# A change to a kernel

A Trainium2 kernel in Tile for eight cores. Each change is traced through the code before it is run; then its result is given, and at the end why.

## The inputs

From the reference program:

~~~python
kernel_name = 'mk_recurrent_d1_jaxref_r8_e8dd9a'
~~~

The reference program's inputs, by name, type and shape, before any split over the cores:

~~~text
L0_attn_x: bfloat16 [2, 2048, 128]
L0_attn_time_decay: bfloat16 [16, 1]
L0_attn_time_first: bfloat16 [16, 1]
L0_attn_time_mix: bfloat16 [1, 1, 128]
L0_attn_Wk: bfloat16 [128, 128]
L0_attn_Wv: bfloat16 [128, 128]
L0_attn_Wr: bfloat16 [128, 128]
L0_attn_Wo: bfloat16 [128, 128]
L0_ffn_Wg: bfloat16 [128, 8]
L0_ffn_bg: bfloat16 [8]
L0_ffn_W1: bfloat16 [8, 128, 512]
L0_ffn_b1: bfloat16 [8, 512]
L0_ffn_W2: bfloat16 [8, 512, 128]
L0_ffn_b2: bfloat16 [8, 128]
~~~

## The kernel

This version passes the check below.

~~~python
import functools
import concourse.bass as bass
from concourse import mybir
from concourse.libnrt import (
    PhysicalAddress,
    get_dma_mask_from_physical,
    logical_to_physical_core_id,
)
from concourse.masks import make_identity
BF = mybir.dt.bfloat16
F16 = mybir.dt.float16
F32 = mybir.dt.float32
U32 = mybir.dt.uint32
POOL = mybir.EngineType.Pool
SP = mybir.EngineType.SP
AF = mybir.ActivationFunctionType
OP = mybir.AluOpType
AX = mybir.AxisListType
NT = 512
CAP = 104
STEP = CAP + 1
def input_shard_spec():
    return {}
@functools.cache
def phys_of(parity):
    return [logical_to_physical_core_id(lg, parity, trn_type="TRN2") for lg in range(128)]
def route(arm, rank):
    base = arm.logical - arm.logical % 8
    dst = phys_of(arm.node_id_4 & 1)[base + rank]
    pa = PhysicalAddress.from_phys(dst)
    return pa.pnc, pa.rid, get_dma_mask_from_physical(arm.pa.phys, dst)
def arriving(arm, senders):
    base = arm.logical - arm.logical % 8
    phys = phys_of(arm.node_id_4 & 1)
    return sum(
        bin(get_dma_mask_from_physical(phys[base + r], arm.pa.phys)).count("1")
        for r in senders
    )
def kernel(tc, ins, outs):
    ctx = [
        tc.sbuf_pool(name="sb", bufs=1),
        tc.sbuf_pool(name="wk", bufs=2),
        tc.psum_pool(name="ps", bufs=1),
        tc.tile_pool(name="dr", bufs=1, space=bass.MemoryType.DRAM),
        tc.manual_schedule(),
    ]
    sb, wk, ps, dr, _ = (c.__enter__() for c in ctx)
    Kernel(tc, ins, outs[0], sb, wk, ps, dr).run()
    for c in reversed(ctx):
        c.__exit__(None, None, None)
def flat(ap):
    return ap.rearrange("p a b -> p (a b)")
IOK = dict(allow_small_or_imprecise_dtypes=True)
B48 = [128, 4, 8]
class Kernel:
    def __init__(self, tc, ins, out, sb, wk, ps, dr):
        self.tc, self.ins, self.out, self.sb, self.wk, self.ps, self.dr = tc, ins, out, sb, wk, ps, dr
        self.nc = tc.nc
    def T(self, name, shape, dt=BF):
        return self.sb.tile(shape, dt, name=name)
    def bank(self, name, tag, shape, dt=F32):
        return self.ps.tile(shape, dt, name=name, tag=tag, bufs={"tr": 2, "sm": 1, "big": 5}[tag])
    def run(self):
        tc, nc, ins, T = self.tc, self.nc, self.ins, self.T
        V, A, G = nc.vector, nc.scalar, nc.gpsimd
        x = ins["L0_attn_x"]
        td, tf, tmix = (ins["L0_attn_time_" + n] for n in ("decay", "first", "mix"))
        Wg, bg, W1, b1, W2, b2 = (ins["L0_ffn_" + n] for n in ("Wg", "bg", "W1", "b1", "W2", "b2"))
        self.every = T("every", [128, 7, 4, 128])
        self.mine = T("mine", [128, 4, 128])
        self.carry = T("carry", [128, 2, 3], F32)
        self.edge = T("edge", [128, 2, 3], F32)
        self.zero1 = T("zero1", [128, 1], F32)
        self.xt = T("xt", [128, 5, 128])
        self.wg = T("wg", [128, 8])
        self.bgb = T("bgb", [128, 8])
        self.small = T("small", [128, 3])
        self.wall = T("wall", [128, 4, 128])
        self.w1 = T("w1", [128, 8, 512])
        self.w2 = T("w2", [128, 8, 4, 128])
        self.b1b = T("b1b", [128, 128])
        self.b2r = T("b2r", [128, 4, 128])
        self.onesb = T("onesb", [128, 512])
        self.oh = T("oh", [128, 128])
        self.cst = T("cst", [128, 2], F32)
        self.dp3 = T("dp3", [128, 3], F32)
        self.sdum = T("sdum", [128, 1], F32)
        self.ident = T("ident", [128, 128])
        xt, wall, small, ident = self.xt, self.wall, self.small, self.ident
        G.memset(self.carry[:], 0.0)
        G.memset(self.zero1[:], 0.0)
        V.memset(self.onesb[:].bitcast(U32), 0x3F803F80)
        V.memset(xt[:, 4, :].bitcast(U32), 0)
        V.memset(self.cst[:, 0:1], 1e-5)
        V.memset(self.cst[:, 1:2], 60.0)
        V.memset(self.b1b[:].bitcast(U32), 0)
        V.memset(self.oh[:].bitcast(U32), 0)
        V.memset(flat(self.b2r[:]).bitcast(U32), 0)
        V.memset(self.dp3[:, 0:1], 1.0)
        A.activation(self.sdum[:], self.cst[:, 1:2], AF.Sqrt)
        for arm in tc.SwitchCoreId([SP], n=256):
            me = arm.logical % 8
            b, c = me // 4, me % 4
            nc.sync.dma_start(
                out=xt[:, 0:4, :],
                in_=x[b, c * NT : (c + 1) * NT, :].rearrange("(p j) d -> p j d", p=128),
            )
            nc.sync.dma_start(out=self.wg[:], in_=Wg[:, :])
            if c:
                nc.sync.dma_start(out=xt[0:1, 4, :], in_=x[b, c * NT - 1 : c * NT, :])
        wn = ["L0_attn_" + n for n in ("Wk", "Wv", "Wr", "Wo")]
        for i in range(3):
            nc.sync.dma_start(out=wall[:, i, :], in_=ins[wn[i]][:, :])
        A.dma_start(out=self.bgb[:], in_=bg[:].unsqueeze(0).broadcast_to([128, 8]))
        make_identity(nc, ident[:])
        self.rev = T("rev", B48, F32)
        G.iota(self.rev[:], [[0, 4], [-1, 8]], base=8, channel_multiplier=0, **IOK)
        G.dma_start(out=small[:, 2:3], in_=tmix[0, 0, :].unsqueeze(1))
        G.dma_start(out=small[:, 0:1], in_=td[:, :].unsqueeze(1).broadcast_to([16, 8, 1]))
        G.dma_start(out=small[:, 1:2], in_=tf[:, :].unsqueeze(1).broadcast_to([16, 8, 1]))
        nc.sync.dma_start(out=self.w1[:, 0:4], in_=W1[0:4].rearrange("e d h -> d e h"))
        nc.sync.dma_start(
            out=self.b1b[:, 0:32].rearrange("p (e c) -> p e c", c=4),
            in_=b1[:, :].rearrange("e (p c) -> p e c", p=128),
        )
        nc.sync.dma_start(out=self.w2[:, 0:4], in_=W2[0:4].rearrange("e (p c) d -> p e c d", p=128))
        nc.sync.dma_start(out=self.w1[:, 4:8], in_=W1[4:8].rearrange("e d h -> d e h"))
        with tc.collective(
            replica_groups=[list(range(8))], shared_outs=[self.every[:], self.carry[:]], sems=4
        ) as cc:
            self.cc = cc
            self.main()
        o = self.out.rearrange("b (c p j) d -> p (b c) j d", p=128, j=4)
        for arm in tc.SwitchCoreId([SP], n=256):
            if arm.logical % 8 == 0:
                halves = (slice(0, 2), slice(2, 4))
                for hs in halves:
                    nc.sync.dma_start(out=o[:, 0, hs], in_=self.mine[:, hs])
                for hs in halves:
                    nc.sync.dma_start(out=o[:, 1:, hs], in_=self.every[:, :, hs])
    def dummy(self, n, cols=512):
        p = self.bank("dum", "big", [128, 512])
        for _ in range(n):
            self.nc.tensor.matmul(p[:, 0:cols], self.onesb[:, 0:128], self.onesb[:, 0:cols])
    def send_edge(self, i):
        cc = self.cc
        for arm in self.tc.SwitchCoreId([POOL], n=256):
            me = arm.logical % 8
            g, c = me // 4 * 4, me % 4
            for dist in range(1, 4):
                to = (c + dist) % 4
                pnc, rid, mask = route(arm, g + to)
                cc.remote_dma(
                    self.carry[:, i, dist - 1 : dist],
                    self.edge[:, i, dist - 1 : dist] if to > c else self.zero1[:],
                    remote_sem=cc.sems[i],
                    pid=pnc,
                    routing_id=rid,
                    dma_engine_mask=mask,
                )
            cc.wait_inc(
                cc.sems[i],
                arriving(arm, [g + (c + d) % 4 for d in range(1, 4)]),
                acquire=[self.carry[:, i, :]],
            )
    def main(self):
        tc, nc, T, bank, dummy, cc = self.tc, self.nc, self.T, self.bank, self.dummy, self.cc
        V, A, G, PE = nc.vector, nc.scalar, nc.gpsimd, nc.tensor
        xt, wg, bgb, small, wall, b1b, b2r, onesb = (
            getattr(self, n) for n in "xt wg bgb small wall b1b b2r onesb".split()
        )
        ident, cst, sdum, dp3, edge, carry = (getattr(self, n) for n in "ident cst sdum dp3 edge carry".split())
        oh = self.oh[:, 0:32].rearrange("p (a b) -> p a b", b=8)
        lt = T("lt", [128, 128])
        smf = T("smf", [128, 5], F32)
        etf, tm, tm1, D1 = (smf[:, i : i + 1] for i in range(1, 5))
        self.iota = iota = T("iota", [128, 8, CAP], F16)
        rev = self.rev
        self.est = est = T("est", B48, F32)
        self.pcol = T("pcol", [128, 8], F32)
        tio = T("tio", [128, 48], F32)
        Dab = T("Dab", [128, 48], F32)
        dpow = T("dpow", [128, NT], F32)
        S = T("S", [128, 2, 1 + NT])
        V.memset(S[:, :, 0:1], 0.0)
        dummy(4)
        xTp = bank("xTp", "tr", [128, 4, 128], BF)
        xT = T("xT", [128, 4, 128])
        for j in range(4):
            PE.transpose(xTp[:, j, :], xt[:, j, :], ident[:])
        csp = bank("csp", "tr", [128, 8])
        PE.matmul(csp[:], onesb[:, 0:128], wg[:])
        dummy(2)
        wA = T("wA", [128, 3, 128])
        wB = T("wB", [128, 3, 128])
        st = T("st", [128, 5, 6], F32)
        mv = T("mv", [128, 5, 2], F32)
        def stats(j):
            V.bn_stats(st[:, j, :], xt[:, j, :])
        def aggr(j):
            V.bn_aggr(mv[:, j, :], st[:, j, :])
        for h in (0, 2):
            A.copy(flat(xT[:, h : h + 2, :]), flat(xTp[:, h : h + 2, :]))
        G.affine_select(
            lt[:],
            onesb[:, 0:128],
            pattern=[[1, 128]],
            compare_op=OP.is_gt,
            fill=0.0,
            base=0,
            channel_multiplier=-1,
        )
        G.tensor_copy(tm, small[:, 2:3])
        G.tensor_scalar(tm1, small[:, 2:3], -1.0, 1.0, OP.mult, OP.add)
        G.iota(iota[:], [[STEP, 8], [1, CAP]], base=0, channel_multiplier=0, **IOK)
        G.iota(est[:], [[0, 4], [STEP, 8]], base=0, channel_multiplier=0, **IOK)
        for j in range(5):
            stats(j)
        for j in range(5):
            aggr(j)
        std = T("std", [128, 5], F32)
        rstd = T("rstd", [128, 5], F32)
        A.activation(std[:], mv[:, :, 1], AF.Sqrt, bias=cst[:, 0:1])
        nmr = T("nmr", [128, 2], F32)
        G.tensor_scalar(nmr[:], mv[:, 3:5, 0], -1.0, 0.0, OP.mult, OP.add)
        t0 = T("t0", B48, F32)
        t1 = T("t1", B48, F32)
        gp = bank("gp", "sm", B48)
        for j in range(4):
            PE.matmul(gp[:, j, :], xT[:, j, :], wg[:])
        gm = T("gm", B48, F32)
        V.tensor_tensor(
            gm[:], csp[:].unsqueeze(1).broadcast_to(B48), mv[:, 0:4, 0].unsqueeze(2).broadcast_to(B48), OP.mult
        )
        V.tensor_tensor(gm[:], gp[:], gm[:], OP.subtract)
        V.tensor_tensor(
            t0[:], bgb[:].unsqueeze(1).broadcast_to(B48), std[:, 0:4].unsqueeze(2).broadcast_to(B48), OP.mult
        )
        V.reciprocal(rstd[:], std[:])
        A.activation(sdum[:], cst[:, 0:1], AF.Exp)
        self.xn = xn = T("xn", [128, 5, 128])
        def norm(j):
            V.tensor_scalar(xn[:, j, :], xt[:, j, :], mv[:, j, 0:1], rstd[:, j : j + 1], OP.subtract, OP.mult)
        G.tensor_tensor(nmr[:], nmr[:], rstd[:, 3:5], OP.mult)
        for j in (3, 4):
            G.tensor_scalar(xn[:, j, :], xt[:, j, :], rstd[:, j : j + 1], nmr[:, j - 3 : j - 2], OP.mult, OP.add)
        wT = bank("wT", "tr", [128, 512], BF)
        for i in range(3):
            PE.transpose(wT[:, i * 128 : (i + 1) * 128], wall[:, i, :], ident[:])
        dummy(2)
        A.activation(smf[:, 0:2], small[:, 0:2], AF.Exp)
        A.activation(flat(wA[:, 0:2, :]), wT[:, 0:256], AF.Copy, scale=tm)
        A.activation(flat(wB[:, 0:2, :]), wT[:, 0:256], AF.Copy, scale=tm1)
        mx = T("mx", [128, 4], F32)
        V.tensor_tensor(t1[:], gm[:], t0[:], OP.add)
        norm(0)
        V.tensor_reduce(mx[:], t1[:], AX.X, OP.max)
        norm(1)
        V.tensor_tensor(t1[:], t1[:], mx[:].unsqueeze(2).broadcast_to(B48), OP.is_equal)
        norm(2)
        V.tensor_tensor(t1[:], t1[:], rev[:], OP.mult)
        V.tensor_reduce(mx[:], t1[:], AX.X, OP.max)
        V.tensor_tensor(oh, t1[:], mx[:].unsqueeze(2).broadcast_to(B48), OP.is_equal)
        G.iota(tio[:, 0:16], [[-32, 16]], base=0, channel_multiplier=0, **IOK)
        G.iota(tio[:, 16:48], [[-1, 32]], base=0, channel_multiplier=0, **IOK)
        G.iota(self.pcol[:], [[STEP, 8]], base=0, channel_multiplier=1, **IOK)
        xnTp = bank("xnTp", "tr", [128, 5, 128], BF)
        for j in range(5):
            PE.transpose(xnTp[:, j, :], xn[:, j, :], ident[:])
            if j < 4:
                dummy(2, 128)
        xnT = T("xnT", [128, 1 + NT])
        for h in range(2):
            A.copy(
                xnT[:, 1 + 256 * h : 257 + 256 * h].rearrange("d (p j) -> d j p", j=4),
                xnTp[:, 0:4, 64 * h : 64 * h + 64],
            )
            if h == 0:
                A.copy(xnT[:, 0:1], xnTp[:, 4, 0:1])
        A.activation(D1, smf[:, 0:1], AF.Exp, scale=-1.0)
        rk = bank("rk", "sm", [128, 4, 8])
        PE.matmul(flat(rk[:]), lt[:], flat(oh), start=True, stop=False)
        for j in range(3):
            PE.matmul(
                rk[:, j + 1 : 4, :],
                onesb[:, 0:128],
                oh[:, j : j + 1, :].broadcast_to([128, 3 - j, 8]),
                start=False,
                stop=j == 2,
            )
        slot = T("slot", [128, 4], F32)
        V.scalar_tensor_tensor(t1[:], rk[:], float(CAP), est[:], OP.min, OP.add)
        ov = T("ov", B48)
        V.scalar_tensor_tensor(ov[:], rk[:], float(CAP), oh, OP.is_ge, OP.mult)
        V.tensor_tensor(t1[:], t1[:], oh, OP.mult)
        V.tensor_reduce(slot[:], t1[:], AX.X, OP.add)
        P = T("P", [128, 4, 8 * CAP])
        s2 = T("s2", [128, 2, 4], F16)
        sr = T("sr", [128, 2, NT], F16)
        drow = self.dr.tile([2, NT], F16, name="drow")
        for v in range(2):
            G.tensor_scalar(s2[:, v, :], slot[:], 1.0, float(-STEP * v), OP.mult, OP.add)
        nc.sync.dma_start(out=drow[:].rearrange("v (p j) -> p v j", j=4), in_=s2[:])
        nc.sync.dma_start(out=wall[:, 3, :], in_=self.ins["L0_attn_Wo"][:, :])
        W2 = self.ins["L0_ffn_W2"].rearrange("e (p c) d -> p e c d", p=128)
        nc.sync.dma_start(out=self.w2[:, 4:6], in_=W2[:, 4:6])
        nc.sync.dma_start(
            out=flat(sr[0:CAP]),
            in_=drow[:].rearrange("v t -> (v t)").unsqueeze(0).broadcast_to([CAP, 2 * NT]),
        )
        nc.sync.dma_start(out=self.w2[:, 6:8], in_=W2[:, 6:8])
        for j in range(4):
            nc.sync.dma_start(out=b2r[8 * j : 8 * j + 8, j, :], in_=self.ins["L0_ffn_b2"][:, :])
        for j in range(4):
            self.onehot_slots(V, P, slot, j)
        tot = bank("tot", "big", [128, 8])
        most = T("most", [128, 1], mybir.dt.int32)
        dummy(3, 128)
        kvr = [None] * 3
        def project(i):
            p = bank("kvr%d" % i, "tr" if i == 1 else "big", [128, NT])
            PE.matmul(p[:], wA[:, i, :], xnT[:, 1:], start=True, stop=False)
            PE.matmul(p[:], wB[:, i, :], xnT[:, 0:NT], start=False, stop=True)
            kvr[i] = p
        khs = [bank("kh%d" % h, "big", [128, 256]) for h in range(2)]
        for h in range(2):
            PE.matmul(khs[h][:], wA[:, 0, :], xnT[:, 1 + 256 * h : 257 + 256 * h], start=True, stop=False)
            PE.matmul(khs[h][:], wB[:, 0, :], xnT[:, 256 * h : 256 * h + 256], start=False, stop=True)
        for j in range(4):
            PE.matmul(tot[:], onesb[:, 0:128], oh[:, j, :], start=j == 0, stop=j == 3)
        V.tensor_reduce(most[:], tot[:], AX.X, OP.max)
        xgp = [bank("xgp%d" % h, "big", [128, 4 * CAP]) for h in range(2)]
        project(1)
        kt = T("kt", [128, 2, 256], F32)
        self.bm = bm = T("bm", [128, 128])
        kk = T("kk", [128, 2, NT], F32)
        er = T("er", [128, 128, 4], F32)
        for h in range(2):
            A.activation(kt[:, h, :], khs[h][:], AF.Relu, bias=cst[:, 1:2], scale=-1.0)
        for h in range(2):
            A.activation(kk[:, 1, 256 * h : 256 * h + 256], kt[:, h, :], AF.Exp, bias=cst[:, 1:2], scale=-1.0)
        A.activation(Dab[:], tio[:], AF.Exp, scale=smf[:, 0:1])
        A.activation(dp3[:, 1:2], smf[:, 0:1], AF.Exp, scale=-512.0)
        A.activation(dp3[:, 2:3], smf[:, 0:1], AF.Exp, scale=-1024.0)
        b1T = bank("b1T", "sm", [128, 128], BF)
        PE.transpose(b1T[:], b1b[:], ident[:])
        A.copy(bm[:], b1T[:])
        self.gather(P, xgp)
        xg = T("xg", [128, 8, CAP])
        hps = [None] * 8
        hT = [None] * 8
        self.bias(hps, 0)
        self.bias(hps, 1)
        ohTp = bank("ohTp", "sm", [128, 128], BF)
        PE.transpose(ohTp[:], self.oh[:], ident[:])
        ohT = T("ohT", [128, 128])
        A.copy(flat(xg[:, 0:4, :]), xgp[0][:])
        A.copy(flat(xg[:, 4:8, :]), xgp[1][:])
        wT1, wT2 = (lambda e: self.l1(hps, hT, xg, e)), (lambda e: self.l2(hT, yps, Y, e))
        Y = T("Y", [128, 8, 128])
        yps = [None] * 4
        busiest = nc.values_load(
            most[0:1, 0:1], engines=[mybir.EngineType.PE, mybir.EngineType.Activation], min_val=0, max_val=NT
        )
        wT1(0)
        A.activation(wA[:, 2, :], wT[:, 256:384], AF.Copy, scale=tm)
        A.activation(wB[:, 2, :], wT[:, 256:384], AF.Copy, scale=tm1)
        self.bias(hps, 2)
        wT1(1)
        self.bias(hps, 3)
        wT1(2)
        sin = T("sin", [128, 2], F32)
        num = T("num", [128, 128, 4], F32)
        den = T("den", [128, 128, 4], F32)
        cer = T("cer", [128, 128, 4], F32)
        tj = lambda ap: ap.rearrange("p (t j) -> p t j", j=4)
        jm = lambda ap: ap.rearrange("p t j -> p j t")
        def scan(i):
            V.tensor_tensor_scan(S[:, i, 1:], D1.broadcast_to([128, NT]), kk[:, i, :], 0.0, OP.mult, OP.add)
        def edges(i):
            V.tensor_tensor(edge[:, i, :], dp3[:], S[:, i, NT : NT + 1].broadcast_to([128, 3]), OP.mult)
        G.tensor_scalar(flat(den[:]), kk[:, 1, :], etf, 1e-16, OP.mult, OP.add)
        G.tensor_tensor(
            dpow[:].rearrange("p (a b) -> p a b", b=32),
            Dab[:, 16:48].unsqueeze(1).broadcast_to([128, 16, 32]),
            Dab[:, 0:16].unsqueeze(2).broadcast_to([128, 16, 32]),
            OP.mult,
        )
        scan(1)
        V.tensor_tensor(kk[:, 0, 0:256], kk[:, 1, 0:256], kvr[1][:, 0:256], OP.mult)
        edges(1)
        V.tensor_tensor(kk[:, 0, 256:], kk[:, 1, 256:], kvr[1][:, 256:], OP.mult)
        scan(0)
        self.send_edge(1)
        V.tensor_reduce(sin[:, 1:2], carry[:, 1, :], AX.X, OP.add)
        edges(0)
        G.tensor_tensor(flat(den[:]), flat(den[:]), S[:, 1, 0:NT], OP.add)
        G.tensor_scalar(flat(num[:]), kk[:, 0, :], etf, 0.0, OP.mult, OP.add)
        self.send_edge(0)
        G.tensor_tensor(flat(num[:]), flat(num[:]), S[:, 0, 0:NT], OP.add)
        PT = T("PT", [128, 8, NT])
        woT = T("woT", [128, 128])
        rec = T("rec", [128, 4, 128], F32)
        rw = T("rw", [128, 4, 128])
        project(2)
        A.activation(flat(er[:]), kvr[2][:], AF.Tanh, scale=0.5)
        G.tensor_scalar(flat(er[:]), flat(er[:]), 1.0, 1.0, OP.mult, OP.add)
        V.scalar_tensor_tensor(flat(den[:]), dpow[:], sin[:, 1:2], flat(den[:]), OP.mult, OP.add)
        V.tensor_reduce(sin[:, 0:1], carry[:, 0, :], AX.X, OP.add)
        V.reciprocal(rec[:, 0:2], jm(den[:, :, 0:2]))
        for e in range(0, 8, 2):
            self.scatter_rows(V, PT, sr, e)
        yo = [None] * 2
        def finish_num():
            A.activation(cer[:, :, 0:2], tj(dpow[:])[:, :, 0:2], AF.Copy, scale=sin[:, 0:1])
            for h in (0, 2):
                hs = slice(h, h + 2)
                if h:
                    G.tensor_scalar(cer[:, :, hs], tj(dpow[:])[:, :, hs], sin[:, 0:1], 0.0, OP.mult, OP.add)
                G.tensor_tensor(num[:, :, hs], num[:, :, hs], cer[:, :, hs], OP.add)
                G.tensor_tensor(num[:, :, hs], num[:, :, hs], er[:, :, hs], OP.mult)
            V.tensor_tensor(rw[:, 0:2, :], rec[:, 0:2, :], jm(num[:, :, 0:2]), OP.mult)
            for j in (2, 3):
                V.reciprocal(rec[:, j], den[:, :, j])
        def open_yo(h):
            yo[h] = bank("yo%d" % h, "big", [128, 2, 128])
            PE.matmul(flat(yo[h][:]), ohT[:], flat(b2r[:, 2 * h : 2 * h + 2, :]), start=True, stop=False)
        for e in range(8):
            if e == 2:
                finish_num()
            wT2(e)
            if e + 3 < 8:
                wT1(e + 3)
            if e + 4 < 8:
                self.bias(hps, e + 4)
            if e == 2:
                A.copy(ohT[:], ohTp[:])
            if e == 3:
                woTp = bank("woTp", "sm", [128, 128], BF)
                PE.transpose(woTp[:], wall[:, 3, :], ident[:])
            if e == 4:
                A.mul(woT[:], woTp[:], 0.5)
            if e == 6:
                open_yo(0)
                open_yo(1)
                with tc.If(busiest > CAP):
                    self.overflow(xnT, ov, yo)
            if e == 7:
                A.activation(sdum[:], cst[:, 0:1], AF.Silu)
        for h in range(2):
            for j in range(2):
                self.scatter(yo, PT, Y, h, j, range(6))
                if (h, j) == (1, 0):
                    for i in range(2):
                        self.scatter(yo, PT, Y, 0, i, range(6, 8), i == 1)
                    sp0 = bank("sp0", "big", [128, 2, 128])
                    for i in range(2):
                        PE.matmul(sp0[:, i, :], rw[:, i, :], woT[:])
        for i in range(2):
            self.scatter(yo, PT, Y, 1, i, range(6, 8), i == 1)
        w = T("w", [128, 4, 128])
        sl = T("sl", [128, 4, 128], F32)
        A.activation(sl[:, 0:2, :], yo[0][:], AF.Silu)
        A.activation(sl[:, 2:4, :], yo[1][:], AF.Silu)
        sp1 = [bank("sp1%d" % j, "tr", [128, 128]) for j in range(2)]
        def weigh(j):
            V.tensor_tensor(rw[:, j, :], rec[:, j, :], num[:, :, j], OP.mult)
            PE.matmul(sp1[j - 2][:], rw[:, j, :], woT[:])
        weigh(2)
        V.tensor_tensor(w[:, 0:2, :], sl[:, 0:2, :], sp0[:], OP.mult)
        weigh(3)
        for i in range(2):
            hs = slice(2 * i, 2 * i + 2)
            if i:
                for j in (2, 3):
                    V.tensor_tensor(w[:, j, :], sl[:, j, :], sp1[j - 2][:], OP.mult)
            V.tensor_tensor(self.mine[:, hs, :], w[:, hs, :], xt[:, hs, :], OP.add)
            for arm in tc.SwitchCoreId([POOL], n=256):
                me = arm.logical % 8
                sem = cc.sems[2 + i]
                if me == 0:
                    cc.wait_inc(sem, arriving(arm, range(1, 8)), acquire=[self.every[:, :, hs, :]])
                else:
                    pnc, rid, mask = route(arm, 0)
                    cc.remote_dma(
                        self.every[:, me - 1, hs, :],
                        self.mine[:, hs, :],
                        remote_sem=sem,
                        pid=pnc,
                        routing_id=rid,
                        dma_engine_mask=mask,
                    )
    def overflow(self, xnT, ov, yo):
        PE, A, T = self.nc.tensor, self.nc.scalar, self.T
        b1f = T("b1f", [128, 32], F32)
        A.copy(b1f[:], self.b1b[:, 0:32])
        ovp = self.bank("ovp", "sm", [8, 4, 128], BF)
        for j in range(4):
            PE.transpose(ovp[:, j, :], ov[:, j, :], self.ident[:])
        off = T("off", [8, NT])
        A.activation(
            off[:].rearrange("e (p j) -> e j p", j=4), ovp[:], AF.Copy, scale=float(2.0**120), bias=-float(2.0**120)
        )
        yT = self.bank("yT", "big", [128, NT])
        for e in range(8):
            hd = self.wk.tile([128, 4, NT], BF, name="hd")
            for c in range(4):
                p = self.bank("hd%d" % (c % 2), "big", [128, NT])
                PE.matmul(p[:], self.w1[:, e, c::4], xnT[:, 1:], start=True, stop=False)
                PE.matmul(p[:], self.ident[0:8, e : e + 1].broadcast_to([8, 128]), off[:], start=False, stop=True)
                A.activation(hd[:, c, :], p[:], AF.Relu, bias=b1f[:, 4 * e + c : 4 * e + c + 1])
            for c in range(4):
                PE.matmul(yT[:], self.w2[:, e, c, :], hd[:, c, :], start=e + c == 0, stop=e + c == 10)
        ys = T("ys", [128, NT])
        A.copy(ys[:], yT[:])
        for j in range(4):
            PE.matmul(yo[j // 2][:, j % 2, :], ys[:, j::4], self.ident[:], start=False, stop=False)
    def onehot_slots(self, eng, P, slot, j):
        eng.tensor_scalar(P[:, j, :], flat(self.iota[:]), slot[:, j : j + 1], None, OP.is_equal)
    def gather(self, P, xgp):
        for j in range(4):
            for h in range(2):
                self.nc.tensor.matmul(
                    xgp[h][:],
                    self.xn[:, j, :],
                    P[:, j, 4 * CAP * h : 4 * CAP * (h + 1)],
                    start=j == 0,
                    stop=j == 3,
                )
    def scatter_rows(self, eng, PT, sr, e):
        eng.tensor_scalar(
            flat(PT[0:CAP, e : e + 2, :]), flat(sr[0:CAP]), self.pcol[0:CAP, e : e + 1], None, OP.is_equal
        )
    def bias(self, hps, e):
        hps[e] = self.bank("hp", "big", [128, 4, CAP])
        self.nc.tensor.matmul(
            hps[e][:],
            self.bm[:],
            self.ident[:, 4 * e : 4 * e + 4].unsqueeze(2).broadcast_to([128, 4, CAP]),
            start=True,
            stop=False,
        )
    def l1(self, hps, hT, xg, e):
        hp = hps[e]
        for c in range(4):
            self.nc.tensor.matmul(hp[:, c, :], self.w1[:, e, c::4], xg[:, e, :], start=False, stop=c == 3)
        hT[e] = self.wk.tile([128, 4, CAP], BF, name="hT", bufs=4)
        self.nc.scalar.activation(hT[e][:], hp[:], AF.Relu)
    def l2(self, hT, yps, Y, e):
        if e % 2 == 0:
            yps[e // 2] = self.bank("yp", "tr", [128, 2, 128])
        yp = yps[e // 2]
        for c in range(4):
            self.nc.tensor.matmul(yp[0:CAP, e % 2, :], hT[e][:, c, :], self.w2[:, e, c, :], start=c == 0, stop=c == 3)
        if e % 2:
            self.nc.scalar.copy(flat(Y[0:CAP, e - 1 : e + 1, :]), flat(yp[0:CAP]))
    def scatter(self, yo, PT, Y, h, j, experts, last=False):
        t = 2 * h + j
        for e in experts:
            self.nc.tensor.matmul(
                yo[h][:, j, :],
                PT[0:CAP, e, t::4],
                Y[0:CAP, e, :],
                start=False,
                stop=last and e == 7,
            )
~~~

## The check

Each version is built for the chip and then run in the instruction-level simulator with its race detector on. The run must end, and the outputs must be finite and agree with the reference within bounds. A version can fail by a data race, a semaphore race, a deadlock, NaN or inf, wrong values, a read of memory that it has not written, or a refusal by the build. The simulator fills memory that was never written with NaN and refuses most reads of bytes that still belong to an earlier tile. Tile gives a tile its slot at its first write; tiles of one tag take their slots in the order in which the code first writes them, while other ready work may be reordered; a deadlock over slots is found when the kernel is built.

## Change 1, to the kernel above

~~~diff
--- before.py
+++ after.py
@@ -109,7 +109,7 @@
             if c:
                 nc.sync.dma_start(out=xt[0:1, 4, :], in_=x[b, c * NT - 1 : c * NT, :])
         wn = ["L0_attn_" + n for n in ("Wk", "Wv", "Wr", "Wo")]
-        for i in range(3):
+        for i in range(4):
             nc.sync.dma_start(out=wall[:, i, :], in_=ins[wn[i]][:, :])
         A.dma_start(out=self.bgb[:], in_=bg[:].unsqueeze(0).broadcast_to([128, 8]))
         make_identity(nc, ident[:])
@@ -245,7 +245,7 @@
         for j in (3, 4):
             G.tensor_scalar(xn[:, j, :], xt[:, j, :], rstd[:, j : j + 1], nmr[:, j - 3 : j - 2], OP.mult, OP.add)
         wT = bank("wT", "tr", [128, 512], BF)
-        for i in range(3):
+        for i in range(4):
             PE.transpose(wT[:, i * 128 : (i + 1) * 128], wall[:, i, :], ident[:])
         dummy(2)
         A.activation(smf[:, 0:2], small[:, 0:2], AF.Exp)
@@ -301,7 +301,6 @@
         for v in range(2):
             G.tensor_scalar(s2[:, v, :], slot[:], 1.0, float(-STEP * v), OP.mult, OP.add)
         nc.sync.dma_start(out=drow[:].rearrange("v (p j) -> p v j", j=4), in_=s2[:])
-        nc.sync.dma_start(out=wall[:, 3, :], in_=self.ins["L0_attn_Wo"][:, :])
         W2 = self.ins["L0_ffn_W2"].rearrange("e (p c) d -> p e c d", p=128)
         nc.sync.dma_start(out=self.w2[:, 4:6], in_=W2[:, 4:6])
         nc.sync.dma_start(
@@ -315,7 +314,11 @@
             self.onehot_slots(V, P, slot, j)
         tot = bank("tot", "big", [128, 8])
         most = T("most", [128, 1], mybir.dt.int32)
-        dummy(3, 128)
+        ohTp = bank("ohTp", "big", [128, 128], BF)
+        PE.transpose(ohTp[:], self.oh[:], ident[:])
+        ohT = T("ohT", [128, 128])
+        A.copy(ohT[:], ohTp[:])
+        dummy(2, 128)
         kvr = [None] * 3
         def project(i):
             p = bank("kvr%d" % i, "tr" if i == 1 else "big", [128, NT])
@@ -345,15 +348,14 @@
         b1T = bank("b1T", "sm", [128, 128], BF)
         PE.transpose(b1T[:], b1b[:], ident[:])
         A.copy(bm[:], b1T[:])
+        woT = T("woT", [128, 128])
+        A.mul(woT[:], wT[:, 384:512], 0.5)
         self.gather(P, xgp)
         xg = T("xg", [128, 8, CAP])
         hps = [None] * 8
         hT = [None] * 8
         self.bias(hps, 0)
         self.bias(hps, 1)
-        ohTp = bank("ohTp", "sm", [128, 128], BF)
-        PE.transpose(ohTp[:], self.oh[:], ident[:])
-        ohT = T("ohT", [128, 128])
         A.copy(flat(xg[:, 0:4, :]), xgp[0][:])
         A.copy(flat(xg[:, 4:8, :]), xgp[1][:])
         wT1, wT2 = (lambda e: self.l1(hps, hT, xg, e)), (lambda e: self.l2(hT, yps, Y, e))
@@ -399,12 +401,10 @@
         self.send_edge(0)
         G.tensor_tensor(flat(num[:]), flat(num[:]), S[:, 0, 0:NT], OP.add)
         PT = T("PT", [128, 8, NT])
-        woT = T("woT", [128, 128])
         rec = T("rec", [128, 4, 128], F32)
         rw = T("rw", [128, 4, 128])
         project(2)
         A.activation(flat(er[:]), kvr[2][:], AF.Tanh, scale=0.5)
-        G.tensor_scalar(flat(er[:]), flat(er[:]), 1.0, 1.0, OP.mult, OP.add)
         V.scalar_tensor_tensor(flat(den[:]), dpow[:], sin[:, 1:2], flat(den[:]), OP.mult, OP.add)
         V.tensor_reduce(sin[:, 0:1], carry[:, 0, :], AX.X, OP.add)
         V.reciprocal(rec[:, 0:2], jm(den[:, :, 0:2]))
@@ -413,13 +413,12 @@
         yo = [None] * 2
         def finish_num():
             A.activation(cer[:, :, 0:2], tj(dpow[:])[:, :, 0:2], AF.Copy, scale=sin[:, 0:1])
-            for h in (0, 2):
-                hs = slice(h, h + 2)
-                if h:
-                    G.tensor_scalar(cer[:, :, hs], tj(dpow[:])[:, :, hs], sin[:, 0:1], 0.0, OP.mult, OP.add)
+            for hs in (slice(0, 2), slice(2, 3), slice(3, 4)):
+                if hs.start == 2:
+                    G.tensor_tensor(rw[:, 0:2, :], rec[:, 0:2, :], jm(num[:, :, 0:2]), OP.mult)
+                    G.tensor_scalar(cer[:, :, 2:4], tj(dpow[:])[:, :, 2:4], sin[:, 0:1], 0.0, OP.mult, OP.add)
                 G.tensor_tensor(num[:, :, hs], num[:, :, hs], cer[:, :, hs], OP.add)
-                G.tensor_tensor(num[:, :, hs], num[:, :, hs], er[:, :, hs], OP.mult)
-            V.tensor_tensor(rw[:, 0:2, :], rec[:, 0:2, :], jm(num[:, :, 0:2]), OP.mult)
+                G.scalar_tensor_tensor(num[:, :, hs], er[:, :, hs], 1.0, num[:, :, hs], OP.add, OP.mult)
             for j in (2, 3):
                 V.reciprocal(rec[:, j], den[:, :, j])
         def open_yo(h):
@@ -433,14 +432,7 @@
                 wT1(e + 3)
             if e + 4 < 8:
                 self.bias(hps, e + 4)
-            if e == 2:
-                A.copy(ohT[:], ohTp[:])
-            if e == 3:
-                woTp = bank("woTp", "sm", [128, 128], BF)
-                PE.transpose(woTp[:], wall[:, 3, :], ident[:])
-            if e == 4:
-                A.mul(woT[:], woTp[:], 0.5)
-            if e == 6:
+            if e == 7:
                 open_yo(0)
                 open_yo(1)
                 with tc.If(busiest > CAP):
@@ -467,8 +459,8 @@
             V.tensor_tensor(rw[:, j, :], rec[:, j, :], num[:, :, j], OP.mult)
             PE.matmul(sp1[j - 2][:], rw[:, j, :], woT[:])
         weigh(2)
+        weigh(3)
         V.tensor_tensor(w[:, 0:2, :], sl[:, 0:2, :], sp0[:], OP.mult)
-        weigh(3)
         for i in range(2):
             hs = slice(2 * i, 2 * i + 2)
             if i:
~~~

### Trace

1. The hunks in order.
   - The first `wall` loop runs 4 trips, so Wo lands in `wall[:,3,:]` at the start.
   - The `wT` transposes run 4 trips, adding columns 384:512 (tag `tr`).
   - The late `wall[:,3,:]` DMA is removed.
   - `ohTp` moves from tag `sm` to tag `big`, is transposed before the projections and copied at once to `ohT`; `dummy(3,128)` becomes `dummy(2,128)`.
   - `woT` is made from `wT[:,384:512]` after `bm`. The old `ohTp` and `woT` lines go.
   - The separate `er` + 1 on GpSimd goes.
   - `finish_num` has three slices, a fused `G.scalar_tensor_tensor`, and `rw[:,0:2]` on GpSimd.
   - The `ohT` copy and `woTp` (tag `sm`) go from the expert loop; opening `yo` and the overflow `If` move from e == 6 to e == 7.
   - `weigh(3)` moves before the first `w` product.

2. Wo load. `wn` has four names, the fourth `"L0_attn_Wo"`, so i = 3 is in range and `wall` is [128,4,128]. Trips 0, 1 and 2 are unchanged; trip 3 writes `wall[:,3,:]`. The new reader is `PE.transpose(wT[:, 384:512], wall[:, 3, :], ident[:])`. Its writer is that DMA under the same tile, so the tracked dependency covers it. The removed late DMA had only the old `woTp` transpose as reader, and that is gone too.

3. Does `wT` hold four blocks? It is [128,512] bf16, 1024 bytes of a 2048-byte bank. Each transpose writes an even count of 128 two-byte elements at byte offsets 0, 256, 512 and 768, all word aligned. The Trainium skill's PSUM page says such a transpose clears the bank's written bits but not its data, and lands each element at its own address. Blocks 0 to 2 therefore survive trip 3. This closes.

4. Slots of `tr`, two of them. First writes run: `xTp`, `csp`, `wT`, `xnTp`, `kvr1`, four `yp`, two `sp1`. The last reader of `wT` is still `A.activation(wB[:, 2, :], wT[:, 256:384]...)` after `wT1(0)`, so its lifetime does not grow. The new `A.mul(woT[:], wT[:, 384:512], 0.5)` sits earlier on ScalarE. `kvr1` takes the bank of `xnTp`, and `yp` 0 comes after the `wT` reads are queued. No cycle appears.

5. Slots of `big`, five of them. Name the slot of `ohTp` 0. A round-robin trace gives: `ohTp` 0, the dummy 1, `kh0` 2, `kh1` 3, `tot` 4, `xgp0` 0, `xgp1` 1, `hp` 0 in 2, `hp` 1 in 3, `hp` 2 in 4, `hp` 3 in 0, `kvr2` in 1, `hp` 4 in 2, `hp` 5 in 3, `hp` 6 in 4, `hp` 7 in 0, `yo0` in 1, `yo1` in 2, `sp0` in 3. Can TensorE wait on a reader that waits on later TensorE work?
   - `xgp0` needs `A.copy(ohT[:], ohTp[:])`, which needs only the transpose already issued; on ScalarE it sits after `D1` and before the `kt` activations.
   - `hp` 0 and 1 need the two `kt` activations, which read `khs`, issued before the gather.
   - `hp` 2 needs `V.tensor_reduce(most[:], tot[:]...)`.
   - `hp` 3 needs the first `xg` copy, which needs the gather only.
   - `kvr2` needs the second `xg` copy.
   - `yo0` needs the tanh, which precedes the expert loop.
   Every release looks backwards. This closes.

6. Slots of `sm`, one. The sequence is now `gp`, `rk`, `b1T`, `ovp`. `b1T` is released by `A.copy(bm[:], b1T[:])`, long before the `If`. `rk` has its two vector reads before `b1T`.

7. `ohT` contents. `self.oh` is zeroed over 128 columns, and its first 32 are written by the `is_equal` into `oh`. The transpose comes after the `rk` matmuls, which already read `oh`, so the writer precedes it. Output and input are both bf16. Row 8j+e of `ohT` meets `b2r` row 8j+e in `open_yo`, as needed. `ohT` is defined once, and `open_yo` closes over that name.

8. The move to e == 7. In the old text `wT2(6)` came before the `If` and `wT2(7)` after. Now `wT2(7)` and its `Y` copy come first, then `open_yo(0)`, `open_yo(1)`, the `If`, then the Silu table activation. The first `self.scatter` comes after the loop, so each `yo` bank still gets `start=True` over all 256 columns before any accumulation. Inside the `If`, live `big` tiles are `yo0`, `yo1`, `yT` and two `hd` banks, five exactly. All `hp` were read by e == 4, when `wT1(7)` ran. `sp0` is first written after the `If`. `yp` 3 no longer stays open across the `If`. This closes.

9. `er`. Formerly GpSimd added 1, then multiplied. Now `G.scalar_tensor_tensor(num[:, :, hs], er[:, :, hs], 1.0, num[:, :, hs], OP.add, OP.mult)` gives (er + 1)·num. `er` has no other reader, so no line expects the already shifted value. The 0.5 stays in `woT`. All operands are fp32 in SBUF and of shape [128,128,k], and the output matches its second input element for element. Is the operation accepted on GpSimd? The Trainium skill does not say; the engine page only forbids PSUM operands, and there are none. This remains a small doubt.

10. Loop in `finish_num`, three trips. Trip `0:2`: `cer[:,:,0:2]` from ScalarE, add, fused multiply. Trip `2:3`: `rw[:,0:2]` is made from the finished `num[:,:,0:2]`, then `cer[:,:,2:4]` is written, then num column 2. Trip `3:4`: `cer` column 3 was written in the previous trip, then num column 3. Each num column is treated once. `rec[:,0:2]` comes from VectorE before `scatter_rows`, and VectorE does not wait there on these GpSimd lines, so no circular wait forms. The GpSimd page warns that consecutive Pool instructions are no barrier between cores; here each partition is read and written by the same core, and dependencies are tracked besides.

11. `rw[:,0:2]` on GpSimd has three SBUF operands of [128,2,128], fp32 inputs and a bf16 output. Its reader is the `sp0` matmul, by the same tile. Columns 2 and 3 are written by `weigh` on VectorE in other bytes.

12. `weigh(3)` earlier. `weigh(2)` and `weigh(3)` write the two `sp1` banks, which need the last two `yp` released by the `Y` copies. The `w` product reads `sp0` in a different tag. VectorE waits for `num`, which needs no later VectorE line.

13. Remaining waits. The semaphores of `send_edge` and of the output sends are untouched. The `sr` load still reads the `drow` tile after its store, and the removed Wo DMA between them carried no needed wait. SBUF tiles only moved in place, with the same names and sizes.

14. Weighing. No order, slot or value fault was found. The riskiest new access is the fused GpSimd operation on `num`; its SBUF-only fp32 operands and unchanged arithmetic speak for acceptance. The next is `ohTp` in `big`, closed by the immediate `A.copy(ohT[:], ohTp[:])`. The forecast is that the version passes.

Verdict before the run: it passes the check (chance of passing: 83 in 100).

### Result

The version was refused by the build.

~~~text
ValueError: I-3209: Engine Pool is invalid for TensorScalarPtr instruction. Must be DVE. A scalar_tensor_tensor runs only on the Vector engine (DVE), and the compiler refuses the program. Use nc.vector.scalar_tensor_tensor
~~~

## Trying a fix

The message names a TensorScalarPtr instruction on engine Pool and says that a scalar_tensor_tensor runs only on the Vector engine. Step 9 left this acceptance as a small doubt. The line that change 1 added in `finish_num` is `G.scalar_tensor_tensor(num[:, :, hs], er[:, :, hs], 1.0, num[:, :, hs], OP.add, OP.mult)`, and `G` is `nc.gpsimd`. It is the only such call on `G` in the printed kernel; the others are on `V`. The build refuses the opcode on that engine, so SBUF placement and fp32 operands cannot help. A repair has to form (er + 1) * num on an engine that takes the form. Moving the line to `V` keeps the fusion, whereas splitting it on `G` would bring back the separate addition that the change removed.

~~~diff
--- before.py
+++ after.py
@@ -419,5 +419,5 @@
                     G.tensor_scalar(cer[:, :, 2:4], tj(dpow[:])[:, :, 2:4], sin[:, 0:1], 0.0, OP.mult, OP.add)
                 G.tensor_tensor(num[:, :, hs], num[:, :, hs], cer[:, :, hs], OP.add)
-                G.scalar_tensor_tensor(num[:, :, hs], er[:, :, hs], 1.0, num[:, :, hs], OP.add, OP.mult)
+                V.scalar_tensor_tensor(num[:, :, hs], er[:, :, hs], 1.0, num[:, :, hs], OP.add, OP.mult)
             for j in (2, 3):
                 V.reciprocal(rec[:, j], den[:, :, j])
~~~

The only Pool scalar_tensor_tensor is gone and the arithmetic is the same. The new risk is a circular wait between `V` and `G`: each product waits for the addition on `G`, which needs `sin`, `cer` and earlier products, all issued before it. The product `rw[:, 0:2]` on `G` waits for the first `V` product only. No tile or slot is added. A second fault that the refusal hid, such as one over PSUM slots, remains possible but looks unlikely. Chance of passing: 88 in 100.

The patched version passed the check.

The run confirms that the patch cures the fault for the check; the patched version was not run on a chip. The fused form stays, and only the three products move from Pool to the Vector engine, which gives up that part of the change. In the forecast, "waits for the first `V` product only" is false: `rw[:, 0:2]` also reads `rec[:, 0:2]`, from a reciprocal that `V` issues earlier.

## Why change 1 failed

The rule comes from the build's message: this operation exists on one engine, whatever the memory, shape or dtype of its operands. The algebra of the new line was right. Before the change, the same arithmetic stood on Pool as a `G.tensor_scalar` that adds 1 and a `G.tensor_tensor` that multiplies, and that split kept it legal. The Pool product into `rw[:, 0:2, :]` stays in the patched version, so it was not the obstacle.

On a chip. The build refuses this version, so no program exists and nothing reaches a chip.

The trace in hindsight. Step 9 stood at the faulty line and let it go. It found only a ban on PSUM operands and left "a small doubt", so the absence of a prohibition was taken as leave to run. Step 14 then counted "SBUF-only fp32 operands and unchanged arithmetic" in favour, though neither bears on which engine has the instruction.

The printed code gave a strong hint, if not the rule: all three `scalar_tensor_tensor` calls of the passing kernel are on `V`, while Pool got (er + 1)·num as a `tensor_scalar` and a `tensor_tensor`. The other Pool operations in the changed lines, `tensor_tensor` and `tensor_scalar`, had a precedent on Pool there; the fused one had none.

Steps 4 and 5 also place tiles by different rules: step 5 deals out `big` slots in turn, while step 4 gives `kvr1` the bank of `xnTp`, which turn order would not (it would be `wT`'s). Step 5's list also leaves out the `yT` and the 32 `hd` tiles that the overflow arm writes between `yo1` and `sp0`; dealt out in turn at their first writes, the fourth `hd` would fall on the slot of `yo0`, which is still open, so strict turn order cannot be the rule there. The placements are thus not established by the trace, though the patched version, with the same tile order, built and passed.

To carry over. When a change fuses operations or moves one to another engine, check that this engine accepts that very instruction. `scalar_tensor_tensor` belongs to the Vector engine only, even with every operand in SBUF.
